# A change to a kernel

A Trainium2 kernel in raw Bass. Each change is traced through the code before it is run; then its result is given, and at the end why.

## The inputs

The reference program's inputs, by name, type and shape:

~~~text
x: float32 [4, 512, 256]
ctx_1024: float32 [4, 512, 256]
L0_xattn_Wq: float32 [256, 256]
L0_xattn_bq: float32 [256]
L0_xattn_Wk: float32 [256, 256]
L0_xattn_bk: float32 [256]
L0_xattn_Wv: float32 [256, 256]
L0_xattn_bv: float32 [256]
L0_xattn_Wo: float32 [256, 256]
L0_xattn_bo: float32 [256]
L0_ffn_gate_w: float32 [8, 256]
L0_ffn_gate_b: float32 [8]
L0_ffn_w0: float32 [8, 512, 256]
L0_ffn_b0: float32 [8, 512]
L0_ffn_w1: float32 [8, 512, 256]
L0_ffn_b1: float32 [8, 512]
L0_ffn_w2: float32 [8, 256, 512]
L0_ffn_b2: float32 [8, 256]
~~~

## The kernel

This version passes the check below. Parts that the changes do not touch are left out, as marked.

~~~python
from contextlib import ExitStack
import concourse.bass as bass
from concourse import mybir
P = 128
ALU = mybir.AluOpType
ACT = mybir.ActivationFunctionType
F32 = mybir.dt.float32
F32R = mybir.dt.float32r
BF16 = mybir.dt.bfloat16
I32 = mybir.dt.int32
U32 = mybir.dt.uint32
AX_X = mybir.AxisListType.X
B, L, D = 4, 512, 256
H, HD = 16, 16
E, FH = 8, 512
TOPK = 3
HALF = L // 2
DT = D // P
TILES = B * L // P
TPB = L // P
NPAIR = B * H
EPS = 1e-5
KINDS = 4
# ... lines 24 to 34 stand in the diff
C_TABS = C_INV + KINDS * 256
C_ID = 0
C_IND = C_ID + P
C_TRI = C_IND + 16
C_ONE = C_TRI + P
C_IOTA = C_ONE + P
C_PART = C_IOTA + P
C_THR = C_PART + 1
C_TILE = C_THR + TILES
C_ROW = C_TILE + TILES
C_END = C_ROW + 1
def build(nc, x, ctx_in, wqkvo, bqk, bvo, gate_w, gate_b, w_01, w_2, b_ffn, tabs, const, out):
    with ExitStack() as ctx:
        def sem(name):
            return ctx.enter_context(nc.semaphore(name))
        KB16 = TILES * D * 4
        AT_WH, AT_WL, AT_W2 = 0, E * W01 * 4, 2 * E * W01 * 4
        AT_C, AT_F = AT_WH + E * W01 * 2, AT_WH + E * W01 * 2 + KB16
# ... lines 53 to 59 stand in the diff
        AT_CST = AT_BHOT + RING * P * 4
        AT_SMALL = (AT_CST + C_END * 4 + 31) // 32 * 32
        base = (nc.sbuf_base + 31) // 32 * 32
        def at(name, offset, shape, dt=F32):
            return nc.alloc_sbuf_tensor_at(name, shape, dt, offset=base + offset)
        small_at = [AT_SMALL]
        def small(name, shape, dt=F32):
            t = at(name, small_at[0], shape, dt)
            n = 4
            for m in shape[1:]:
                n *= m
            small_at[0] += (n + 31) // 32 * 32
            return t
        wh = at("wh", AT_WH, [P, E * W01], F32R)
        wl = at("wl", AT_WL, [P, E * W01], F32R)
        w2 = at("w2", AT_W2, [P, E * W2])
        tab = at("tab", AT_TABS, [P, C_TABS])
        cst = at("cst", AT_CST, [P, C_END])
# ... lines 78 to 81 left out
        before = cst[:, C_TRI:C_ONE]
        ones = cst[:, C_ONE:C_IOTA]
        iota = cst[:, C_IOTA:C_PART]
        part_no = cst[:, C_PART:C_THR]
        thresholds = cst[:, C_THR:C_TILE]
        tile_no = cst[:, C_TILE:C_ROW]
        bias_row = cst[:, C_ROW:C_END]
        w_att = at("w_att", AT_WATT, [P, 4, DT, D])
        wq, wk, wv, wo = (w_att[:, n] for n in range(4))
        gw = small("gw", [P, DT, E])
        gb = small("gb", [P, E])
        qk_bias = small("qk_bias", [P, 2, DT])
        v_bias = at("v_bias", AT_RT, [1, D])
        o_bias = at("o_bias", AT_RT + 1024, [P, D])
        pt = at("pt", AT_RT + 2048, [P, KINDS, NPAIR])
        w_t = at("w_t", AT_RT + 3072, [P, 4, NPAIR])
# ... lines 98 to 104 stand in the diff
        buf_f = at("buf_f", AT_F, [P, TILES * D])
        buf_g = at("buf_g", AT_G, [P, TILES * D])
        HALF_E = DT * FH
        EARLY = 4
        raw_a = [at(f"raw_a{n}", AT_G + n * HALF_E * 4, [P, HALF_E])[:, :] for n in range(4)]
# ... lines 110 to 116 stand in the diff
        q_spec = [buf_d[:, n * 2048:n * 2048 + 1024].rearrange("p (c f) -> p c f", c=DT) for n in range(2)]
        k_spec = [buf_d[:, n * 2048 + 1024:n * 2048 + 2048].rearrange("p (c f) -> p c f", c=DT) for n in range(2)]
# ... lines 119 to 121 left out
        uv_c = buf_f[:, :].rearrange("p (b o c d) -> p b o c d", b=B, o=2, c=2)
# ... lines 123 to 132 left out
        c_mask = buf_d[0:NPAIR, 4 * W_:4 * W_ + L]
        c_w = buf_d[0:NPAIR, 5 * W_:5 * W_ + L]
        w_uv = buf_d[0:NPAIR, 6 * W_:6 * W_ + L]
        top8 = small("top8", [P, 8])
        top3 = small("top3", [P, 8])
        t_neg = small("t_neg", [P, 4])
        t_exp = small("t_exp", [P, 4])
        nyq = small("nyq", [P, DT])
        stats = small("stats", [P, TILES, 6])
        moments = small("moments", [P, TILES, 2])
# ... lines 143 to 187 stand in the diff
        s_bias = sem("s_bias")
        s_prod, s_heads, s_pt = sem("s_prod"), sem("s_heads"), sem("s_pt")
        s_corr, s_ceo = sem("s_corr"), sem("s_ceo")
        s_neg, s_exp, s_wuv = sem("s_neg"), sem("s_exp"), sem("s_wuv")
        s_wtr, s_wt, s_wsp, s_wse, s_wtab = sem("s_wtr"), sem("s_wt"), sem("s_wsp"), sem("s_wse"), sem("s_wtab")
        s_yre, s_yim, s_vb = sem("s_yre"), sem("s_yim"), sem("s_vb")
# ... lines 194 to 209 stand in the diff
            n = [0]
            def link(ins):
                n[0] += 1
                ins.then_inc(step, 1)
                eng.wait_ge(step, n[0])
            return link
        N_C, N_X, N_QK = DT * B, 2 * DT * B, 4 * DT * B
        FILLS = N_QK + 2 * B
        @block.sync
# ... lines 219 to 227 stand in the diff
                sp.dma_start(raw_a[n % 4], w_01[n // 2][:, (n % 2) * HALF_E:(n % 2 + 1) * HALF_E]).then_inc(
                    s_raw[n % 4], 16)
            sp.wait_ge(s_lo, 2 * EARLY)
            sp.dma_start(bias_raw[0:E, :], b_ffn).then_inc(s_fb, 16)
            sp.dma_start(bias_raw[32:32 + E, :], b_ffn).then_inc(s_fb, 16)
            for n in range(2 * EARLY, 2 * E):
                m = n - 2 * EARLY
                if m == 0:
# ... lines 236 to 250 stand in the diff
            def split_lo(n, raw):
# ... lines 252 to 258 stand in the diff
                nc.gpsimd.tensor_tensor(uv_c[:, b, 1], lo, hi, ALU.subtract).then_inc(s_uvc, 1)
            pool.wait_ge(s_small, 16 * 5)
            nc.gpsimd.tensor_scalar(qk_bias[:, :, :], qk_bias[:, :, :], float(L), None, ALU.mult).then_inc(s_bias, 1)
            nc.gpsimd.tensor_scalar(v_bias[:, :], v_bias[:, :], float(L), None, ALU.mult).then_inc(s_bias, 1)
            for n in range(2 * EARLY):
                split_lo(n, raw_a[n % 4])
            pool.wait_ge(s_xn, B)
            for t in range(TILES):
                nc.gpsimd.tensor_tensor(xs[:, t, :], xs[:, t, :], o_bias[:, :], ALU.add).then_inc(s_xbo, 1)
# ... lines 268 to 285 left out
            def z_second(b):
                for jt in range(DT):
# ... lines 288 to 290 left out
                    nc.gpsimd.tensor_tensor(zt[:, jt, b, HALF:L], z[:, 0:HALF], z[:, HALF:L],
                                            ALU.subtract).then_inc(s_zt2, 1)
# ... lines 293 to 300 left out
            for n in range(2 * EARLY, 2 * E):
                split_lo(n, raw_b[n % 2])
            def gather(i):
                nc.gpsimd.indirect_dma_start(
# ... lines 305 to 319 stand in the diff
                    pool.wait_ge(s_sc, 16 * i)
                nc.gpsimd.indirect_dma_start(
                    out=out_rows, out_offset=bass.IndirectOffsetOnAxis(idx[:, 1, i:i + 1], axis=0),
                    in_=yb[i % RING], in_offset=None, bounds_check=B * L - 1, oob_is_err=False,
                    compute_op=ALU.add).then_inc(s_sc, 16)
# ... lines 325 to 334 stand in the diff
            act.dma_start(gw[:, :, :], gate_w.rearrange("(c p) e -> p c e", p=P)).then_inc(s_small, 16)
            act.dma_start(gb[:, :], gate_b.broadcast_to([P, E])).then_inc(s_small, 16)
            def copy(o, i):
                return nc.scalar.activation(o, i, ACT.Copy)
            def split_hi(n, raw, ready, count):
                act.wait_ge(ready, count)
                copy(wh[:, n * HALF_E:(n + 1) * HALF_E], raw[:, :]).then_inc(s_hi, 1)
# ... lines 342 to 346 left out
            def norm(n, src, dst, done):
                b = n % B
                act.wait_ge(s_rstd, n + 1)
                for t in range(b * TPB, (b + 1) * TPB):
                    ins = nc.scalar.activation(dst[:, t, 0:D], src[:, t, :], ACT.Identity,
                                               scale=rstd[:, t:t + 1], bias=nmr[:, t:t + 1])
                ins.then_inc(done, 1)
            def evacuate(n):
                act.wait_ge(s_fill, n + 1)
                bank = ps[n % 4]
                if n < N_C:
                    dst = c_spec[:, n % DT, n // DT, :]
# ... lines 359 to 365 stand in the diff
                    if b == 0 and m == 0:
                        act.wait_ge(s_uvx, 2 * B)
# ... lines 368 to 373 left out
                copy(dst, bank[:, :]).then_inc(s_evac, 1)
# ... lines 375 to 392 left out
            copy(pt[:, :, :].rearrange("p k n -> p (k n)"), ps[4][:, 0:KINDS * NPAIR]).then_inc(s_pt, 1)
            act.wait_ge(s_corr, 1)
            nc.scalar.activation(c_eo, ps[5][0:NPAIR, :], ACT.Copy, scale=1.0 / HD).then_inc(s_ceo, 1)
# ... lines 396 to 398 left out
            nc.scalar.activation(c_exp, corr[:, 0:L], ACT.Exp, bias=t_neg[0:NPAIR, 0:1]).then_inc(s_exp, 1)
# ... lines 400 to 405 left out
            copy(w_t[:, :, :].rearrange("p c n -> p (c n)"), ps[6][:, 0:4 * NPAIR]).then_inc(s_wt, 1)
            act.wait_ge(s_wsp, 1)
            copy(w_spec[:, :, :].rearrange("p k n -> p (k n)"), ps[7][:, 0:KINDS * NPAIR]).then_inc(s_wse, 1)
            def z_out(b):
                for n in range(b * DT, (b + 1) * DT):
# ... lines 411 to 414 left out
                    copy(z_tmp[n % 4], ps[n % 4][:, :]).then_inc(s_zc, 1)
            def gate_out(b):
                for n in (2 * b, 2 * b + 1):
                    act.wait_ge(s_gt, n + 1)
                    if n == 0:
                        act.wait_ge(s_lo, 2 * EARLY)
                    if n >= 2:
                        act.wait_ge(s_lg, n - 1)
                    copy(gate_t[:, n % 2].rearrange("p c t -> p (c t)"), ps[n % 2][:, :]).then_inc(s_gtc, 1)
# ... lines 424 to 427 left out
            norm(B, xs, xn2, s_xn2)
            for b in range(1, B):
                root(B + b)
# ... lines 431 to 476 stand in the diff
                for n in range(RING):
                    step(i0 + n, n)
            for n in range(RING):
                step(BLOCKS - RING + n, n, ahead=RING - n)
        @block.vector
        def _(dve):
            link = chain(dve, v_step)
            tt, ts = nc.vector.tensor_tensor, nc.vector.tensor_scalar
            def ln_stats(b, src):
# ... lines 486 to 492 left out
                ts(var[:, c], moments[:, c, 1], EPS, None, ALU.add).then_inc(s_var, 1)
            def ln_scale(n):
# ... lines 495 to 498 left out
                link(tt(ltmp[:, c], rstd[:, c], rstd[:, c], ALU.mult))
                link(tt(ltmp[:, c], ltmp[:, c], var[:, c], ALU.mult))
                link(ts(ltmp[:, c], ltmp[:, c], -0.5, 1.5, ALU.mult, ALU.add))
                link(tt(rstd[:, c], rstd[:, c], ltmp[:, c], ALU.mult))
                nc.vector.scalar_tensor_tensor(out=nmr[:, c], in0=moments[:, c, 0], scalar=-1.0,
                                               in1=rstd[:, c], op0=ALU.mult, op1=ALU.mult).then_inc(s_rstd, 1)
            def uv(b):
                dve.wait_ge(s_xn, b + 1)
                lo, hi = xn[:, b * TPB:b * TPB + 2, :], xn[:, b * TPB + 2:b * TPB + 4, :]
# ... lines 508 to 513 stand in the diff
                if b:
                    ln_scale(b - 1)
                if b > 1:
                    uv(b - 2)
            ln_scale(B - 1)
            uv(B - 2)
            uv(B - 1)
# ... lines 521 to 552 left out
            ts(t_neg[0:NPAIR, 0:1], top8[0:NPAIR, 0:1], -1.0, None, ALU.mult).then_inc(s_neg, 1)
# ... lines 554 to 561 left out
            tt(w_uv[:, 0:HALF], c_w[:, 0:HALF], c_w[:, HALF:L], ALU.add).then_inc(s_wuv, 1)
            tt(w_uv[:, HALF:L], c_w[:, 0:HALF], c_w[:, HALF:L], ALU.subtract).then_inc(s_wuv, 1)
# ... lines 564 to 592 left out
            def z_first(b):
                for jt in range(DT):
# ... lines 595 to 597 left out
                    tt(zt[:, jt, b, 0:HALF], z[:, 0:HALF], z[:, HALF:L], ALU.add).then_inc(s_zt, 1)
            def residual(b):
                for m in range(2):
# ... lines 601 to 603 left out
                    tt(v, v, ps[4 + n % 4][:, :], ALU.add).then_inc(s_x1, 1)
                dve.wait_ge(s_x1, 2 * (b + 1))
# ... lines 606 to 626 left out
            for r in (0, 32):
                ins = nc.vector.tensor_copy(bias_hi[r:r + E, :], bias_raw[r:r + E, :])
# ... lines 629 to 634 stand in the diff
                return a.unsqueeze(2).broadcast_to([P, TILES, E])
            def over_t(a):
                return a.unsqueeze(1).broadcast_to([P, TILES, E])
            dve.wait_ge(s_lg, TILES // 2)
            link(tt(te(lg), te(ps[2][:, 0:TILES * E]), over_t(gb[:, :]), ALU.add))
            for src, mask, k in ((lg, m1, 0), (lg2, m2, 1)):
                link(nc.vector.tensor_reduce(r16[:, k, :], te(src), AX_X, ALU.max))
                link(tt(te(rtmp), te(src), over_e(r16[:, k, :]), ALU.is_equal))
                link(nc.vector.scalar_tensor_tensor(out=te(cand), in0=te(rtmp), scalar=-float(E),
                                                    in1=over_t(iota[:, 0:E]), op0=ALU.mult, op1=ALU.add))
                link(nc.vector.tensor_reduce(r16[:, 4 + k, :], te(cand), AX_X, ALU.min))
                link(tt(te(mask), te(cand), over_e(r16[:, 4 + k, :]), ALU.is_equal))
                if k == 0:
                    link(nc.vector.scalar_tensor_tensor(out=lg2, in0=mask, scalar=PAD, in1=lg,
                                                        op0=ALU.mult, op1=ALU.add))
            tt(r16[:, 2, :], r16[:, 1, :], r16[:, 0, :], ALU.subtract).then_inc(s_m12, 1)
            link(tt(rtmp, m1, m2, ALU.add))
            nc.vector.tensor_copy(cand, rtmp).then_inc(s_hot, 1)
            dve.wait_ge(s_rexp, 1)
# ... lines 654 to 664 stand in the diff
            link(nc.vector.tensor_copy(cum_a, ps[3][:, P:2 * P]))
            src, dst = cum_a, cum_b
            sh = 1
            while sh < TILES:
                w = sh * E
                nc.vector.tensor_copy(dst[:, 0:w], src[:, 0:w])
                link(tt(dst[:, w:], src[:, w:], src[:, 0:TILES * E - w], ALU.add))
# ... lines 672 to 693 left out
            nc.vector.tensor_copy(eb_i[:, :], eb[:, :]).then_inc(s_slot, 1)
            ts(e_hot[:, :], eb[:, :], bias_row, None, ALU.is_equal).then_inc(s_slot, 1)
            link(tt(rank, rank, src, ALU.add))
            link(tt(rank, rank, tot, ALU.subtract))
            link(nc.vector.scalar_tensor_tensor(out=te(rank), in0=over_t(r8[:, 3, :]), scalar=float(P),
                                                in1=te(rank), op0=ALU.mult, op1=ALU.add))
            for k, mask in enumerate((m1, m2)):
                link(tt(rtmp, mask, rank, ALU.mult))
                link(nc.vector.tensor_reduce(slot_f[:, k * TILES:(k + 1) * TILES], te(rtmp), AX_X, ALU.add))
            link(nc.vector.tensor_copy(slot_i[:, 0, :], slot_f[:, :]))
# ... lines 704 to 755 stand in the diff
            for n in range(RING):
                step(BLOCKS - RING + n, n, ahead=RING - n)
        @block.tensor
        def _(pe):
            mm = nc.tensor.matmul
            fills = [0]
            def fill_start():
                if fills[0] >= 4:
                    pe.wait_ge(s_evac, fills[0] - 3)
# ... lines 765 to 773 stand in the diff
                            for c in range(2):
# ... lines 775 to 783 stand in the diff
                    for jt in range(DT):
                        pe.wait_ge(s_prod, 2 * DT * b + DT * r + jt + 1)
                        for o in range(2):
                            k = 2 * o + r
                            dst = ps[4][:, k * NPAIR + b * H + jt * 8:k * NPAIR + b * H + jt * 8 + 8]
# ... lines 789 to 794 stand in the diff
                        bank = fill_start()
                        for dt in range(DT):
                            ins = mm(bank[:, :], w[:, dt, jt * P:(jt + 1) * P], spec[:, dt, b, :],
                                     start=(dt == 0), stop=(dt == DT - 1))
                        ins.then_inc(s_fill, 1)
                if b:
# ... lines 801 to 806 stand in the diff
                             start=(r == 0), stop=(r == 1))
            ins.then_inc(s_corr, 1)
            for b in range(B):
                for o in range(2):
                    bank = fill_start()
                    for r in range(2):
                        k = 2 * o + r
                        for dt in range(DT):
                            ins = mm(bank[:, r * 256:(r + 1) * 256], c_spec[:, dt, b, k * P:(k + 1) * P],
# ... lines 816 to 842 left out
            def out_proj(b):
                pe.wait_ge(s_zt, DT * (b + 1))
                pe.wait_ge(s_zt2, DT * (b + 1))
                for m in range(2):
# ... lines 847 to 849 left out
                    if n >= 4:
                        pe.wait_ge(s_x1, n - 3)
                    for t in range(2):
                        for jt in range(DT):
                            at = (2 * m + t) * P
# ... lines 855 to 871 left out
            for n in range(TILES // 2):
                pe.wait_ge(s_xn2, n // 2 + 1)
                if n >= 2:
                    pe.wait_ge(s_gtc, n - 1)
                for t in range(2):
                    for c in range(DT):
                        ins = nc.tensor.transpose(ps[n % 2][:, (t * DT + c) * P:(t * DT + c + 1) * P],
                                                  xn2[:, 2 * n + t, c * P:(c + 1) * P], ident)
                ins.then_inc(s_gt, 1)
                if n:
                    gate_rows(n - 1)
            gate_rows(TILES // 2 - 1)
# ... lines 884 to 896 stand in the diff
                    pe.wait_ge(s_xtc, i)
                for c in range(DT):
                    ins = nc.tensor.transpose(ps[4][:, c * P:(c + 1) * P], xg[n][:, c * P:(c + 1) * P], ident)
                ins.then_inc(s_xtp, 1)
            def hidden(half, n, bank, e, done):
                mm(bank[:, :], bhot[n][:, :], f_bias[:, half * FH:(half + 1) * FH], start=True, stop=False)
                for c in range(DT):
                    cols = bass.ds(e * W01 + (half * DT + c) * FH, FH)
                    mm(bank[:, :], xt_hi[:, c, :], wl[:, cols], start=False, stop=False)
                    mm(bank[:, :], xt_hi[:, c, :], wh[:, cols], start=False, stop=False)
                    ins = mm(bank[:, :], xt_lo[:, c, :], wh[:, cols], start=False, stop=(c == DT - 1))
                ins.then_inc(done, 1)
            def act_in(i, n):
                pe.wait_ge(s_act, i + 1)
# ... lines 911 to 924 stand in the diff
            def h1_part(i, n, e):
                pe.wait_ge(s_bh, i + 1)
                pe.wait_ge(s_xtc, i + 1)
                if not (isinstance(i, int) and i == 0):
                    pe.wait_ge(s_sil, i)
                hidden(1, n, ps[0], e, s_h1)
            def h0_part(i, n, e):
                if not (isinstance(i, int) and i == 0):
                    pe.wait_ge(s_act, i)
                hidden(0, n, ps[2], e, s_h0)
            def step(i, n, turn, ahead=RING):
                m, k = (n + 1) % RING, (n + 2) % RING
                if ahead > 1:
                    e = expert(i + 1)
                    h1_part(i + 1, m, e)
                act_in(i, n)
                if ahead > 1:
# ... lines 942 to 956 stand in the diff
                for n in range(RING):
                    step(i0 + n, n, i0 // RING)
            for n in range(RING):
                step(BLOCKS - RING + n, n, BLOCKS // RING - 1, ahead=RING - n)
_OUTS = [((B, L, D), "float32")]
def tables():
    import numpy as np
    c, tab = np.zeros((P, C_END)), np.zeros((P, C_TABS))
    f, t = np.arange(P), np.arange(HALF)
# ... lines 966 to 974 left out
    inv[0, 0] = 1.0 / L
    inv[1, 0] = alt / L
    tab[:, C_FWD:C_INV] = fwd.reshape(2, 2, P, 2 * P).transpose(2, 0, 1, 3).reshape(P, -1)
    tab[:, C_INV:C_TABS] = inv.transpose(1, 0, 2).reshape(P, -1)
    c[:, C_ID:C_IND] = np.eye(P)
    c[:, C_IND:C_IND + 8] = np.arange(P)[:, None] // HD == np.arange(8)[None]
    c[:, C_IND + 8:C_TRI] = -c[:, C_IND:C_IND + 8]
    c[:, C_TRI:C_ONE] = np.arange(P)[:, None] < np.arange(P)[None]
    c[:, C_ONE:C_IOTA] = 1
# ... lines 984 to 990 stand in the diff
def kernel(**inputs):
# ... lines 992 to 998 left out
    tabs, const = tables()
# ... lines 1000 to 1021 left out
~~~

## The check

Each version is built for the chip and then run in the instruction-level simulator with its race detector on. The run must end, and the outputs must be finite and agree with the reference within bounds. A version can fail by a data race, a semaphore race, a deadlock, NaN or inf, wrong values, a read of memory that it has not written, or a refusal by the build. The simulator fills memory that was never written with NaN and refuses most reads of bytes that still belong to an earlier tile.

## Change 1, to the kernel above

~~~diff
--- before.py
+++ after.py
@@ -24,11 +24,11 @@
 BLOCKS = (2 * B * L + E * (P - 1)) // P
 RING = 3
 BLOCKS_PAD = BLOCKS + 2
-ROW = D + E
 W01 = 2 * DT * FH
 W2 = (FH // P) * D
 BCOLS = 2 * FH + D
 FAR = 4096.0
+HOTS = 3
 PAD = -3.0e38
 C_FWD = 0
 C_INV = C_FWD + 4 * 256
@@ -53,7 +53,7 @@
         AT_D, AT_E = AT_WL + E * W01 * 2, AT_WL + E * W01 * 2 + KB16
         AT_XS, AT_G = AT_W2, AT_W2 + KB16
         AT_B = AT_W2 + E * W2 * 4
-        AT_TABS = AT_B + TILES * ROW * 4
+        AT_TABS = AT_B + TILES * D * 4
         AT_WATT = AT_TABS + C_TABS * 4
         AT_RT = AT_WATT + 4 * DT * D * 4
         AT_BHOT = AT_RT + 12 * TILES * E * 4
@@ -98,7 +98,7 @@
         w_spec = at("w_spec", AT_RT + 4096, [P, KINDS, NPAIR])
         w_re2 = at("w_re2", AT_RT + 5120, [P, 2, NPAIR])
         xs = at("xs", AT_XS, [P, TILES, D])
-        buf_b = at("buf_b", AT_B, [P, TILES * ROW])
+        buf_b = at("buf_b", AT_B, [P, TILES * D])
         buf_c = at("buf_c", AT_C, [P, TILES * D])
         buf_d = at("buf_d", AT_D, [P, TILES * D])
         buf_e = at("buf_e", AT_E, [P, TILES * D])
@@ -110,7 +110,7 @@
         raw_b = [at(f"raw_b{n}", AT_WATT + n * HALF_E * 4, [P, HALF_E])[:, :] for n in range(2)]
         xn = buf_b[:, 0:TILES * D].rearrange("p (t d) -> p t d", d=D)
         v_spec = buf_b[:, 0:B * KINDS * D].rearrange("p (b k j) -> p b k j", b=B, k=KINDS)
-        xn2 = buf_b[:, :].rearrange("p (t r) -> p t r", r=ROW)
+        xn2 = xn
         cs = buf_c[:, :].rearrange("p (t d) -> p t d", d=D)
         x_spec = buf_c[:, :].rearrange("p (c b f) -> p c b f", c=DT, b=B)
         uv_x = buf_d[:, :].rearrange("p (b o c d) -> p b o c d", b=B, o=2, c=2)
@@ -143,45 +143,52 @@
         ln = small("ln", [P, 5, TILES])
         var, sd, rstd, nmr, ltmp = (ln[:, n] for n in range(5))
         warm = small("warm", [P, 1])
-        rt = at("rt", AT_RT, [P, 12, TILES * E])
+        rt = at("rt", AT_RT, [P, 10, TILES * E])
         lg, lg2, m1, m2, cum_a, cum_b, tot, rank, rtmp, cand = (rt[:, n] for n in range(10))
-        r16 = small("r16", [P, 8, TILES])
+        r16 = small("r16", [P, 9, TILES])
         r8 = small("r8", [P, 6, E])
         nbt = small("nbt", [P, E * TILES])
         slot_f = small("slot_f", [P, 2 * TILES])
         slot_i = small("slot_i", [P, 3, 2 * TILES], I32)
-        slot_b = small("slot_b", [P, 2, 2 * TILES])
-        pos_hot = buf_g[:, 0:2 * TILES * P // 2].bitcast(BF16).rearrange("p (n s) -> p n s", s=P)
-        blk_hot = buf_g[:, TILES * P:TILES * P + 2 * TILES * 3 * BLOCKS // 2].bitcast(BF16).rearrange(
-            "p (n v s) -> p n v s", v=3, s=BLOCKS)
-        eb_t = buf_g[:, 0:BLOCKS_PAD * E]
+        slot_b = small("slot_b", [P, 2, 2 * TILES], BF16)
+        iota_b = small("iota_b", [P, P], BF16)
+        tile_b = small("tile_b", [P, TILES], BF16)
+        g_part = small("g_part", [P, HOTS, 2 * TILES], BF16)
+        g_rest = small("g_rest", [P, 2 * TILES])
+        NS = 2 * TILES
+        hots = at("hots", AT_B, [P, NS * (P + HOTS * BLOCKS)], BF16)
+        pos_hot = hots[:, 0:NS * P].rearrange("p (n s) -> p n s", s=P)
+        blk_hot = hots[:, NS * P:].rearrange("p (v n s) -> p v n s", v=HOTS, s=BLOCKS)
+        eb_t = buf_g[:, 2560:2560 + BLOCKS_PAD * E]
         eb = small("eb", [P, BLOCKS_PAD])
         eb_i = small("eb_i", [P, BLOCKS_PAD], I32)
         e_hot = small("e_hot", [P, BLOCKS_PAD])
         idx_f = small("idx_f", [P, 3, BLOCKS])
+        slot_gate = small("slot_gate", [P, BLOCKS_PAD])
         idx = small("idx", [P, 2, BLOCKS_PAD], I32)
         gate_t = buf_g[:, 0:1024].rearrange("p (n c t) -> p n c t", n=2, c=DT * 2)
         bias_raw = buf_g[0:64, 1024:1024 + BCOLS]
         bias_hi = at("bias_hi", AT_G + 4 * (1024 + BCOLS), [64, BCOLS], F32R)
         gate_w_of = [small(f"gate_w_of{n}", [P, 1]) for n in range(RING)]
-        ring = at("ring", AT_B, [P, RING * (FH + D + ROW) + FH])
-        sil = [ring[:, n * FH:(n + 1) * FH] for n in range(RING)]
-        act_t = ring[:, RING * FH:(RING + 1) * FH].rearrange("p (c t) -> p c t", c=FH // P)
-        YB_AT = (RING + 1) * FH
-        yb = [ring[:, YB_AT + n * D:YB_AT + (n + 1) * D] for n in range(RING)]
-        XG_AT = YB_AT + RING * D
-        xg = [ring[:, XG_AT + n * ROW:XG_AT + (n + 1) * ROW] for n in range(RING)]
+        sil = [at(f"sil{n}", AT_B + n * FH * 4, [P, FH])[:, :] for n in range(RING)]
+        act_hi = at("act_hi", AT_B + RING * FH * 4, [P, FH // P, P], F32R)
+        act_lo = at("act_lo", AT_B + (RING + 1) * FH * 4, [P, FH // P, P], F32R)
+        w2_hi = at("w2_hi", AT_B + (RING + 2) * FH * 4, [P, W2], F32R)
+        w2_lo = at("w2_lo", AT_RT, [P, W2], F32R)
+        xg = [at(f"xg{n}", AT_WATT + n * D * 4, [P, D])[:, :] for n in range(RING)]
+        yb = [at(f"yb{n}", AT_WATT + (RING + n) * D * 4, [P, D])[:, :] for n in range(RING)]
         xt_hi = at("xt_hi", AT_TABS, [P, DT, P], F32R)
         xt_lo = at("xt_lo", AT_TABS + D * 4, [P, DT, P], F32R)
         f_bias = at("f_bias", AT_TABS + 2 * D * 4, [P, BCOLS], F32R)
         bhot = [at(f"bhot{n}", AT_BHOT + n * P * 4, [P, P], F32R) for n in range(RING)]
-        xn2_dram = nc.dram_tensor("xn2_dram", [B * L, ROW], F32).ap()
+        xn2_dram = nc.dram_tensor("xn2_dram", [B * L, D], F32).ap()
         out_rows = out.rearrange("b l d -> (b l) d")
         ps = [ctx.enter_context(nc.psum_tensor(f"ps{n}", [P, 512], F32)) for n in range(8)]
+        s_fwd, s_inv = sem("s_fwd"), sem("s_inv")
         s_cst, s_watt, s_small, s_fb = sem("s_cst"), sem("s_watt"), sem("s_small"), sem("s_fb")
         s_x = [sem(f"s_xin{b}") for b in range(B)]
         s_c = [sem(f"s_cin{b}") for b in range(B)]
-        s_uvc, s_uvx = sem("s_uvc"), sem("s_uvx")
+        s_uvc0, s_uvc, s_uvx = sem("s_uvc0"), sem("s_uvc"), sem("s_uvx")
         s_xn, s_xbo = sem("s_xn"), sem("s_xbo")
         s_var, s_sd = sem("s_var"), sem("s_sd")
         s_fill, s_evac = sem("s_fill"), sem("s_evac")
@@ -194,16 +201,18 @@
         s_z, s_zc, s_zt, s_o, s_x1 = sem("s_z"), sem("s_zc"), sem("s_zt"), sem("s_o"), sem("s_x1")
         s_xn2, s_gt, s_gtc, s_lg = sem("s_xn2"), sem("s_gt"), sem("s_gtc"), sem("s_lg")
         s_m12, s_rexp, s_hot, s_rank = sem("s_m12"), sem("s_rexp"), sem("s_hot"), sem("s_rank")
-        s_wcol, s_rowd, s_outd = sem("s_wcol"), sem("s_rowd"), sem("s_outd")
+        s_rowd, s_outd = sem("s_rowd"), sem("s_outd")
         s_slot, s_idxp, s_idx = sem("s_slot"), sem("s_idxp"), sem("s_idx")
+        s_gparts, s_gp, s_gs = sem("s_gparts"), sem("s_gp"), sem("s_gs")
         v_step, p_step = sem("v_step"), sem("p_step")
         s_raw = [sem(f"s_raw{n}") for n in range(6)]
-        s_hi, s_lo, s_w2, s_xth, s_gate = sem("s_hi"), sem("s_lo"), sem("s_w2"), sem("s_xth"), sem("s_gate")
+        s_hi, s_lo, s_w2, s_xth = sem("s_hi"), sem("s_lo"), sem("s_w2"), sem("s_xth")
         s_rstd, s_warm, s_used, s_zt2 = sem("s_rstd"), sem("s_warm"), sem("s_used"), sem("s_zt2")
         s_xg = [sem(f"s_xg{n}") for n in range(RING)]
         s_xtp, s_xtc, s_bh = sem("s_xtp"), sem("s_xtc"), sem("s_bh")
         s_h1, s_h0, s_sil, s_act = sem("s_h1"), sem("s_h0"), sem("s_sil"), sem("s_act")
-        s_atp, s_atc, s_yp, s_yb = sem("s_atp"), sem("s_atc"), sem("s_yp"), sem("s_yb")
+        s_w2h, s_w2l, s_atp, s_ath, s_atl = sem("s_w2h"), sem("s_w2l"), sem("s_atp"), sem("s_ath"), sem("s_atl")
+        s_yp, s_yb = sem("s_yp"), sem("s_yb")
         s_sc = sem("s_sc")
         block = ctx.enter_context(nc.Block())
         def chain(eng, step):
@@ -219,9 +228,15 @@
         def _(sp):
             cv = ctx_in.rearrange("b (a p) d -> b p a d", p=P)
             xv = x.rearrange("b (a p) d -> b p a d", p=P)
-            for b in range(B):
-                sp.dma_start(cs[:, b * TPB:(b + 1) * TPB, :], cv[b]).then_inc(s_c[b], 16)
-                sp.dma_start(xs[:, b * TPB:(b + 1) * TPB, :], xv[b]).then_inc(s_x[b], 16)
+            for b in range(B + 1):
+                if b < B:
+                    sp.dma_start(cs[:, b * TPB:(b + 1) * TPB, :], cv[b]).then_inc(s_c[b], 16)
+                if b:
+                    sp.dma_start(xs[:, (b - 1) * TPB:b * TPB, :], xv[b - 1]).then_inc(s_x[b - 1], 16)
+            sp.dma_start(w_att[:, :, :, :].rearrange("p n c j -> p n (c j)"),
+                         wqkvo.rearrange("n p m -> p n m")).then_inc(s_watt, 16)
+            sp.dma_start(cst[:, :], const).then_inc(s_cst, 16)
+            sp.dma_start(tab[:, C_INV:C_TABS], tabs[:, C_INV:C_TABS]).then_inc(s_inv, 16)
             for n in range(2 * EARLY):
                 if n >= 4:
                     sp.wait_ge(s_lo, n - 3)
@@ -236,15 +251,18 @@
                     sp.wait_ge(s_o, TILES // 2)
                 if m == 2:
                     ov = out.rearrange("b (a p) d -> b p a d", p=P)
-                    for b in range(B):
-                        sp.wait_ge(s_x1, 2 * (b + 1))
-                        sp.dma_start(ov[b], xs[:, b * TPB:(b + 1) * TPB, :]).then_inc(s_outd, 16)
+                    nv = xn2_dram.rearrange("(b a p) d -> b p a d", b=B, p=P)
+                    for b in range(B + 1):
+                        if b < B:
+                            sp.wait_ge(s_x1, 2 * (b + 1))
+                            sp.dma_start(ov[b], xs[:, b * TPB:(b + 1) * TPB, :]).then_inc(s_outd, 16)
+                        if b:
+                            sp.wait_ge(s_xn2, b)
+                            sp.dma_start(nv[b - 1], xn2[:, (b - 1) * TPB:b * TPB, :]).then_inc(s_rowd, 16)
                 if m >= 2:
                     sp.wait_ge(s_lo, n - 1)
                 sp.dma_start(raw_b[m % 2], w_01[n // 2][:, (n % 2) * HALF_E:(n % 2 + 1) * HALF_E]).then_inc(
                     s_raw[4 + m % 2], 16)
-            sp.wait_ge(s_wcol, 1)
-            sp.dma_start(xn2_dram.rearrange("(t p) r -> p t r", p=P), xn2).then_inc(s_rowd, 16)
         @block.gpsimd
         def _(pool):
             link = chain(pool, p_step)
@@ -252,7 +270,7 @@
                 pool.wait_ge(s_hi, n + 1)
                 c = slice(n * HALF_E, (n + 1) * HALF_E)
                 nc.gpsimd.tensor_tensor(wl[:, c], raw[:, :], wh[:, c].bitcast(F32), ALU.subtract).then_inc(s_lo, 1)
-            for b in range(B):
+            for b in range(1, B):
                 pool.wait_ge(s_c[b], 16)
                 lo, hi = cs[:, b * TPB:b * TPB + 2, :], cs[:, b * TPB + 2:b * TPB + 4, :]
                 nc.gpsimd.tensor_tensor(uv_c[:, b, 0], lo, hi, ALU.add).then_inc(s_uvc, 1)
@@ -305,15 +323,15 @@
                     out=xg[i % RING], out_offset=None, in_=xn2_dram,
                     in_offset=bass.IndirectOffsetOnAxis(idx[:, 0, i:i + 1], axis=0)).then_inc(s_xg[i % RING], 16)
             pool.wait_ge(s_idx, 1)
-            pool.wait_ge(s_rowd, 16)
+            pool.wait_ge(s_rowd, 16 * B)
             for i in range(RING):
                 gather(i)
-            pool.wait_ge(s_gate, 1)
+            pool.wait_ge(s_xtp, 1)
             gather(RING)
             pool.wait_ge(s_outd, 16 * B)
             for i in range(BLOCKS):
                 if i + RING + 1 < BLOCKS:
-                    pool.wait_ge(s_gate, i + 2)
+                    pool.wait_ge(s_xtp, i + 2)
                     gather(i + RING + 1)
                 pool.wait_ge(s_yb, i + 1)
                 if i:
@@ -325,10 +343,7 @@
             pool.wait_ge(s_sc, 16 * BLOCKS)
         @block.scalar
         def _(act):
-            act.dma_start(tab[:, :], tabs).then_inc(s_cst, 16)
-            act.dma_start(cst[:, :], const).then_inc(s_cst, 16)
-            act.dma_start(w_att[:, :, :, :].rearrange("p n c j -> p n (c j)"),
-                          wqkvo.rearrange("n p m -> p n m")).then_inc(s_watt, 16)
+            act.dma_start(tab[:, 0:C_INV], tabs[:, 0:C_INV]).then_inc(s_fwd, 16)
             act.dma_start(qk_bias[:, :, :].rearrange("p n c -> p (n c)"), bqk).then_inc(s_small, 16)
             act.dma_start(v_bias[:, :], bvo[0:1, :]).then_inc(s_small, 16)
             act.dma_start(o_bias[:, :], bvo[1:2, :].broadcast_to([P, D])).then_inc(s_small, 16)
@@ -359,7 +374,8 @@
                 elif n < N_X:
                     m = n - N_C
                     if m == 0:
-                        act.wait_ge(s_uvc, 2 * B)
+                        act.wait_ge(s_uvc0, 2)
+                        act.wait_ge(s_uvc, 2 * (B - 1))
                     dst = x_spec[:, m % DT, m // DT, :]
                 elif n < N_QK:
                     b, m = divmod(n - N_X, 2 * DT)
@@ -431,46 +447,61 @@
                 if b > 1:
                     gate_out(b - 2)
                 norm(B + b, xs, xn2, s_xn2)
+            def late_hi(n):
+                split_hi(n, raw_b[n % 2], s_raw[4 + n % 2], 16 * ((n - 2 * EARLY) // 2 + 1))
+            late_hi(2 * EARLY)
             gate_out(B - 2)
+            late_hi(2 * EARLY + 1)
             gate_out(B - 1)
+            late_hi(2 * EARLY + 2)
+            act.wait_ge(s_outd, 16 * B)
+            act.dma_start(w2[:, 0:E * W2 // 2].rearrange("p (e w) -> p e w", w=W2),
+                          w_2[0:E // 2].rearrange("e p w -> p e w")).then_inc(s_w2, 16)
+            late_hi(2 * EARLY + 3)
             warm_up(ACT.Exp, 3)
             act.wait_ge(s_m12, 1)
             nc.scalar.activation(r16[:, 3, :], r16[:, 2, :], ACT.Exp).then_inc(s_rexp, 1)
             warm_up(ACT.Silu, 4)
-            for n in range(2 * EARLY, 2 * E):
-                split_hi(n, raw_b[n % 2], s_raw[4 + n % 2], 16 * ((n - 2 * EARLY) // 2 + 1))
-            def xt_out(i, n):
-                e = act.value_load(eb_i[0:1, bass.ds(i, 1)], min_val=0, max_val=E - 1)
+            for n in range(2 * EARLY + 4, 2 * E):
+                late_hi(n)
+            act.wait_ge(s_slot, 2)
+            act.dma_start(w2[:, E * W2 // 2:].rearrange("p (e w) -> p e w", w=W2),
+                          w_2[E // 2:E].rearrange("e p w -> p e w")).then_inc(s_w2, 16)
+            def xt_out(i):
                 act.wait_ge(s_xtp, i + 1)
                 copy(xt_hi[:, :, :].rearrange("p c t -> p (c t)"), ps[4][:, 0:D]).then_inc(s_xth, 1)
-                if not (isinstance(i, int) and i < RING):
-                    act.wait_ge(s_yb, i - RING + 1)
-                copy(gate_w_of[n][:, :], xg[n][:, bass.ds(D + e, 1)]).then_inc(s_gate, 1)
+            def w2_high(i):
+                e = act.value_load(eb_i[0:1, bass.ds(i, 1)], min_val=0, max_val=E - 1)
+                if not (isinstance(i, int) and i == 0):
+                    act.wait_ge(s_yp, i)
+                copy(w2_hi[:, :], w2[:, bass.ds(e * W2, W2)]).then_inc(s_w2h, 1)
             def silu(i, n):
                 act.wait_ge(s_h1, i + 1)
                 nc.scalar.activation(sil[n], ps[0][:, :], ACT.Silu).then_inc(s_sil, 1)
+            def act_high(i):
+                act.wait_ge(s_atp, i + 1)
+                copy(act_hi[:, :, :].rearrange("p c t -> p (c t)"), ps[5][:, :]).then_inc(s_ath, 1)
             def y_out(i, n):
                 act.wait_ge(s_yp, i + 1)
-                act.wait_ge(s_gate, i + 1)
-                nc.scalar.activation(yb[n], ps[6][:, 0:D], ACT.Copy, scale=gate_w_of[n][:, :]).then_inc(s_yb, 1)
-            act.wait_ge(s_outd, 16 * B)
-            act.dma_start(w2[:, 0:E * W2 // 2].rearrange("p (e w) -> p e w", w=W2),
-                          w_2[0:E // 2].rearrange("e p w -> p e w")).then_inc(s_w2, 16)
-            act.wait_ge(s_idxp, 1)
-            act.dma_start(w2[:, E * W2 // 2:].rearrange("p (e w) -> p e w", w=W2),
-                          w_2[E // 2:E].rearrange("e p w -> p e w")).then_inc(s_w2, 16)
-            act.wait_ge(s_slot, 2)
-            xt_out(0, 0)
+                nc.scalar.activation(yb[n], ps[6][:, 0:D], ACT.Copy,
+                                     scale=slot_gate[:, bass.ds(i, 1)]).then_inc(s_yb, 1)
+            xt_out(0)
+            act.wait_ge(s_gs, 1)
             silu(0, 0)
-            xt_out(1, 1)
+            act.wait_ge(s_w2, 32)
+            w2_high(0)
+            xt_out(1)
             def step(i, n, ahead=RING, reused=True):
                 if ahead > 1:
                     silu(i + 1, (n + 1) % RING)
+                act_high(i)
                 if ahead > 2:
-                    xt_out(i + 2, (n + 2) % RING)
+                    xt_out(i + 2)
                 if reused:
                     act.wait_ge(s_sc, 16 * (i + 1 - RING))
                 y_out(i, n)
+                if ahead > 1:
+                    w2_high(i + 1)
             for n in range(RING):
                 step(n, n, reused=False)
             with act.Fori(RING, BLOCKS - RING, RING) as i0:
@@ -508,6 +539,9 @@
                 tt(uv_x[:, b, 0], lo, hi, ALU.add).then_inc(s_uvx, 1)
                 tt(uv_x[:, b, 1], lo, hi, ALU.subtract).then_inc(s_uvx, 1)
             nc.vector.memset(warm[:, :], 0.0).then_inc(s_warm, 1)
+            dve.wait_ge(s_c[0], 16)
+            tt(uv_c[:, 0, 0], cs[:, 0:2, :], cs[:, 2:4, :], ALU.add).then_inc(s_uvc0, 1)
+            tt(uv_c[:, 0, 1], cs[:, 0:2, :], cs[:, 2:4, :], ALU.subtract).then_inc(s_uvc0, 1)
             for b in range(B):
                 dve.wait_ge(s_x[b], 16)
                 ln_stats(b, xs)
@@ -629,6 +663,28 @@
             link(ins)
             nc.vector.tensor_copy(f_bias[0:E, :], bias_hi[0:E, :])
             link(tt(f_bias[32:32 + E, :], bias_raw[32:32 + E, :], bias_hi[32:32 + E, :].bitcast(F32), ALU.subtract))
+            def bias_hot(i, n):
+                if not (isinstance(i, int) and i < RING):
+                    dve.wait_ge(s_yp, i - RING + 1)
+                ts(bhot[n][:, :], ones, e_hot[:, bass.ds(i, 1)], None, ALU.mult).then_inc(s_bh, 1)
+            def xt_low(i):
+                dve.wait_ge(s_xth, i + 1)
+                tt(xt_lo[:, :, :].rearrange("p c t -> p (c t)"), ps[4][:, 0:D],
+                   xt_hi[:, :, :].rearrange("p c t -> p (c t)").bitcast(F32), ALU.subtract).then_inc(s_xtc, 1)
+            def gate(i, n):
+                dve.wait_ge(s_sil, i + 1)
+                dve.wait_ge(s_h0, i + 1)
+                tt(sil[n], sil[n], ps[2][:, :], ALU.mult).then_inc(s_act, 1)
+            def w2_low(i):
+                e = dve.value_load(eb_i[0:1, bass.ds(i, 1)], min_val=0, max_val=E - 1)
+                dve.wait_ge(s_w2h, i + 1)
+                tt(w2_lo[:, :], w2[:, bass.ds(e * W2, W2)], w2_hi[:, :].bitcast(F32), ALU.subtract).then_inc(s_w2l, 1)
+            def act_low(i):
+                dve.wait_ge(s_ath, i + 1)
+                tt(act_lo[:, :, :].rearrange("p c t -> p (c t)"), ps[5][:, :],
+                   act_hi[:, :, :].rearrange("p c t -> p (c t)").bitcast(F32), ALU.subtract).then_inc(s_atl, 1)
+            nc.vector.tensor_copy(iota_b[:, :], iota)
+            nc.vector.tensor_copy(tile_b[:, :], tile_no)
             def te(a):
                 return a.rearrange("p (t e) -> p t e", e=E)
             def over_e(a):
@@ -654,11 +710,6 @@
             link(ts(r16[:, 4, :], r16[:, 3, :], 1.0, None, ALU.add))
             link(nc.vector.reciprocal(r16[:, 5, :], r16[:, 4, :]))
             link(tt(r16[:, 6, :], r16[:, 3, :], r16[:, 5, :], ALU.mult))
-            tt(te(cum_a), te(m1), over_e(r16[:, 5, :]), ALU.mult)
-            link(tt(te(cum_b), te(m2), over_e(r16[:, 6, :]), ALU.mult))
-            dve.wait_ge(s_xn2, B)
-            tt(xn2[:, :, D:ROW], te(cum_a), te(cum_b), ALU.add).then_inc(s_wcol, 1)
-            dve.wait_ge(s_wcol, 1)
             dve.wait_ge(s_rank, 1)
             nc.vector.tensor_copy(rank, ps[3][:, 0:P])
             nc.vector.tensor_copy(tot, ps[3][:, P:2 * P])
@@ -704,52 +755,53 @@
             nc.vector.tensor_single_scalar(slot_i[:, 1, :], slot_i[:, 0, :], 7, ALU.arith_shift_right)
             link(nc.vector.tensor_single_scalar(slot_i[:, 2, :], slot_i[:, 0, :], P - 1, ALU.bitwise_and))
             link(nc.vector.tensor_copy(slot_b[:, :, :], slot_i[:, 1:3, :]))
-            NS = 2 * TILES
-            link(tt(blk_hot[:, :, 0, :], slot_b[:, 0, :].unsqueeze(2).broadcast_to([P, NS, BLOCKS]),
-                    iota[:, 0:BLOCKS].unsqueeze(1).broadcast_to([P, NS, BLOCKS]), ALU.is_equal))
-            ts(blk_hot[:, :, 1, :], blk_hot[:, :, 0, :], part_no, None, ALU.mult)
+            dve.wait_ge(s_rowd, 16 * B)
+            hot = blk_hot[:, 2]
+            link(tt(hot, slot_b[:, 0, :].unsqueeze(2).broadcast_to([P, NS, BLOCKS]),
+                    iota_b[:, 0:BLOCKS].unsqueeze(1).broadcast_to([P, NS, BLOCKS]), ALU.is_equal))
+            ts(blk_hot[:, 0], hot, part_no, None, ALU.mult)
             for k in range(2):
                 sl = slice(k * TILES, (k + 1) * TILES)
-                tt(blk_hot[:, sl, 2, :], blk_hot[:, sl, 0, :],
-                   tile_no.unsqueeze(2).broadcast_to([P, TILES, BLOCKS]), ALU.mult)
-            for k in range(2):
-                sl = slice(k * TILES, (k + 1) * TILES)
+                tt(blk_hot[:, 1, sl], hot[:, sl],
+                   tile_b[:, :].unsqueeze(2).broadcast_to([P, TILES, BLOCKS]), ALU.mult)
                 tt(pos_hot[:, sl, :], slot_b[:, 1, sl].unsqueeze(2).broadcast_to([P, TILES, P]),
-                   iota.unsqueeze(1).broadcast_to([P, TILES, P]), ALU.is_equal).then_inc(s_slot, 1)
+                   iota_b[:, :].unsqueeze(1).broadcast_to([P, TILES, P]), ALU.is_equal).then_inc(s_slot, 1)
             nc.vector.memset(idx[:, :, BLOCKS:BLOCKS_PAD], 0)
+            nc.vector.memset(slot_gate[:, BLOCKS:BLOCKS_PAD], 0)
+            link(nc.vector.tensor_copy(g_part[:, 0, :], r16[:, 5:7, :].rearrange("p k t -> p (k t)")))
+            link(tt(g_rest[:, :], r16[:, 5:7, :].rearrange("p k t -> p (k t)"), g_part[:, 0, :], ALU.subtract))
+            link(nc.vector.tensor_copy(g_part[:, 1, :], g_rest[:, :]))
+            link(tt(g_rest[:, :], g_rest[:, :], g_part[:, 1, :], ALU.subtract))
+            link(nc.vector.tensor_copy(g_part[:, 2, :], g_rest[:, :]))
             dve.wait_ge(s_idxp, 1)
-            link(nc.vector.tensor_copy(idx_f[:, :, :].rearrange("p v s -> p (v s)"), ps[3][:, 0:3 * BLOCKS]))
-            link(nc.vector.scalar_tensor_tensor(out=idx_f[:, 1, :], in0=idx_f[:, 2, :], scalar=float(P),
-                                                in1=idx_f[:, 1, :], op0=ALU.mult, op1=ALU.add))
-            nc.vector.tensor_copy(idx[:, 0, 0:BLOCKS], idx_f[:, 1, :])
-            link(ts(idx_f[:, 0, :], idx_f[:, 0, :], -FAR, FAR, ALU.mult, ALU.add))
-            link(tt(idx_f[:, 1, :], idx_f[:, 1, :], idx_f[:, 0, :], ALU.add))
-            nc.vector.tensor_copy(idx[:, 1, 0:BLOCKS], idx_f[:, 1, :]).then_inc(s_idx, 1)
-            def bias_hot(i, n):
-                ts(bhot[n][:, :], ones, e_hot[:, bass.ds(i, 1)], None, ALU.mult).then_inc(s_bh, 1)
-            def xt_low(i):
-                dve.wait_ge(s_xth, i + 1)
-                tt(xt_lo[:, :, :].rearrange("p c t -> p (c t)"), ps[4][:, 0:D],
-                   xt_hi[:, :, :].rearrange("p c t -> p (c t)").bitcast(F32), ALU.subtract).then_inc(s_xtc, 1)
-            def gate(i, n):
-                dve.wait_ge(s_sil, i + 1)
-                dve.wait_ge(s_h0, i + 1)
-                tt(sil[n], sil[n], ps[2][:, :], ALU.mult).then_inc(s_act, 1)
-            def act_out(i, n):
-                dve.wait_ge(s_atp, i + 1)
-                nc.vector.tensor_copy(act_t.rearrange("p c t -> p (c t)"), ps[5][:, :]).then_inc(s_atc, 1)
+            ts(idx_f[:, 0, :], ps[3][:, BLOCKS:2 * BLOCKS], float(P), -float(P), ALU.mult, ALU.add)
+            link(nc.vector.tensor_copy(idx_f[:, 2, :], ps[3][:, 0:BLOCKS]))
+            link(tt(idx_f[:, 0, :], idx_f[:, 0, :], idx_f[:, 2, :], ALU.add))
+            ts(idx[:, 0, 0:BLOCKS], idx_f[:, 0, :], 0.0, None, ALU.max).then_inc(s_idx, 1)
+            link(ts(idx_f[:, 1, :], idx_f[:, 0, :], 0.0, FAR, ALU.is_lt, ALU.mult))
+            tt(idx[:, 1, 0:BLOCKS], idx_f[:, 1, :], idx_f[:, 0, :], ALU.add).then_inc(s_idx, 1)
+            for v in range(HOTS):
+                tt(blk_hot[:, v], hot, g_part[:, v, :].unsqueeze(2).broadcast_to([P, NS, BLOCKS]),
+                   ALU.mult).then_inc(s_gparts, 1)
             bias_hot(0, 0)
             xt_low(0)
+            bias_hot(1, 1)
+            dve.wait_ge(s_gp, 1)
+            nc.vector.tensor_reduce(slot_gate[:, 0:BLOCKS],
+                                    ps[3][:, 0:HOTS * BLOCKS].rearrange("p (v s) -> p s v", v=HOTS),
+                                    AX_X, ALU.add).then_inc(s_gs, 1)
             gate(0, 0)
-            bias_hot(1, 1)
+            w2_low(0)
             xt_low(1)
             def step(i, n, ahead=RING):
-                act_out(i, n)
+                act_low(i)
                 if ahead > 1:
                     gate(i + 1, (n + 1) % RING)
                 if ahead > 2:
                     bias_hot(i + 2, (n + 2) % RING)
                     xt_low(i + 2)
+                if ahead > 1:
+                    w2_low(i + 1)
             with dve.Fori(0, BLOCKS - RING, RING) as i0:
                 for n in range(RING):
                     step(i0 + n, n)
@@ -765,9 +817,12 @@
                 bank = ps[fills[0] % 4]
                 fills[0] += 1
                 return bank
-            def spectra(uv, ready):
+            def spectra(uv, ready, first_apart):
                 for b in range(B):
-                    pe.wait_ge(ready, 2 * (b + 1))
+                    if first_apart and b == 0:
+                        pe.wait_ge(s_uvc0, 2)
+                    else:
+                        pe.wait_ge(ready, 2 * (b if first_apart else b + 1))
                     for dt in range(DT):
                         bank = fill_start()
                         for o in range(2):
@@ -775,9 +830,9 @@
                                 ins = mm(bank[:, o * 256:(o + 1) * 256], uv[:, b, o, c, dt * P:(dt + 1) * P],
                                          fwd[:, o, c, :], start=(c == 0), stop=(c == 1))
                         ins.then_inc(s_fill, 1)
-            pe.wait_ge(s_cst, 32)
-            spectra(uv_c, s_uvc)
-            spectra(uv_x, s_uvx)
+            pe.wait_ge(s_fwd, 16)
+            spectra(uv_c, s_uvc, True)
+            spectra(uv_x, s_uvx, False)
             pe.wait_ge(s_watt, 16)
             def heads(b):
                 for r in range(2):
@@ -789,6 +844,7 @@
                             ins = mm(dst, prod[b % 2][:, jt, k, :], head_sum[:, 0:8], start=True, stop=True)
                 ins.then_inc(s_heads, 1)
             pe.wait_ge(s_evac, N_X)
+            pe.wait_ge(s_cst, 16)
             for b in range(B):
                 for w, spec in ((wk, c_spec), (wq, x_spec)):
                     for jt in range(DT):
@@ -801,6 +857,7 @@
                     heads(b - 1)
             heads(B - 1)
             pe.wait_ge(s_pt, 1)
+            pe.wait_ge(s_inv, 16)
             for o in range(2):
                 for r in range(2):
                     ins = mm(ps[5][0:NPAIR, o * 256:(o + 1) * 256], pt[:, 2 * o + r, :], inv[:, 2 * o + r, :],
@@ -884,13 +941,18 @@
             pe.wait_ge(s_hot, 1)
             mm(ps[3][:, 0:P], before, cand, start=True, stop=True)
             mm(ps[3][:, P:2 * P], ones, cand, start=True, stop=True).then_inc(s_rank, 1)
-            NS = 2 * TILES
             for n in range(NS):
                 if n % TILES == 0:
                     pe.wait_ge(s_slot, 3 + n // TILES)
-                ins = mm(ps[3][:, 0:3 * BLOCKS], pos_hot[:, n, :], blk_hot[:, n].rearrange("p v s -> p (v s)"),
+                ins = mm(ps[3][:, 0:2 * BLOCKS], pos_hot[:, n, :], blk_hot[:, 0:2, n, :],
                          start=(n == 0), stop=(n == NS - 1))
             ins.then_inc(s_idxp, 1)
+            def slot_gates():
+                pe.wait_ge(s_gparts, HOTS)
+                for n in range(NS):
+                    ins = mm(ps[3][:, 0:HOTS * BLOCKS], pos_hot[:, n, :], blk_hot[:, :, n, :],
+                             start=(n == 0), stop=(n == NS - 1))
+                ins.then_inc(s_gp, 1)
             def xt_in(i, n, rows):
                 pe.wait_ge(s_xg[n], rows)
                 if not (isinstance(i, int) and i == 0):
@@ -911,14 +973,17 @@
                 for c in range(FH // P):
                     ins = nc.tensor.transpose(ps[5][:, c * P:(c + 1) * P], sil[n][:, c * P:(c + 1) * P], ident)
                 ins.then_inc(s_atp, 1)
-            def y_in(i, n, e):
+            def y_in(i, n):
                 if not (isinstance(i, int) and i == 0):
                     pe.wait_ge(s_yb, i)
                 mm(ps[6][:, 0:D], bhot[n][:, :], f_bias[:, 2 * FH:BCOLS], start=True, stop=False)
-                pe.wait_ge(s_atc, i + 1)
+                pe.wait_ge(s_atl, i + 1)
+                pe.wait_ge(s_w2l, i + 1)
                 for c in range(FH // P):
-                    ins = mm(ps[6][:, 0:D], act_t[:, c, :], w2[:, bass.ds(e * W2 + c * D, D)],
-                             start=False, stop=(c == FH // P - 1))
+                    cols = slice(c * D, (c + 1) * D)
+                    mm(ps[6][:, 0:D], act_hi[:, c, :], w2_lo[:, cols], start=False, stop=False)
+                    mm(ps[6][:, 0:D], act_hi[:, c, :], w2_hi[:, cols], start=False, stop=False)
+                    ins = mm(ps[6][:, 0:D], act_lo[:, c, :], w2_hi[:, cols], start=False, stop=(c == FH // P - 1))
                 ins.then_inc(s_yp, 1)
             def expert(i):
                 return pe.value_load(eb_i[0:1, bass.ds(i, 1)], min_val=0, max_val=E - 1)
@@ -942,15 +1007,15 @@
                     h0_part(i + 1, m, e)
                 if ahead > 2:
                     xt_in(i + 2, k, 16 * (turn + (2 if n + 2 >= RING else 1)))
-                y_in(i, n, expert(i))
-            pe.wait_ge(s_lo, 2 * E)
+                y_in(i, n)
             pe.wait_ge(s_slot, 2)
             xt_in(0, 0, 16)
+            slot_gates()
+            pe.wait_ge(s_lo, 2 * E)
             e = expert(0)
             h1_part(0, 0, e)
             h0_part(0, 0, e)
             xt_in(1, 1, 16)
-            pe.wait_ge(s_w2, 32)
             for n in range(RING):
                 step(n, n, 0)
             with pe.Fori(RING, BLOCKS - RING, RING) as i0:
@@ -984,7 +1049,7 @@
     c[:, C_IOTA:C_PART] = np.arange(P)[None]
     c[:, C_PART] = np.arange(P)
     c[:, C_THR:C_TILE] = np.arange(TILES)[None] * P
-    c[:, C_TILE:C_ROW] = np.arange(TILES)[None]
+    c[:, C_TILE:C_ROW] = np.arange(TILES)[None] + 1
     c[:, C_ROW] = -1
     c[0:E, C_ROW] = c[32:32 + E, C_ROW] = np.arange(E)
     return tab.astype(np.float32), c.astype(np.float32)
~~~

### Trace

1. The hunks in order.
- Constants: ROW goes, HOTS=3. AT_B shrinks from 16·264·4 to 16·256·4 = 16384 B. buf_b follows, and xn2 becomes xn.
- Tables: rt has 10 rows. New are bf16 slot_b, iota_b, tile_b, g_part, and g_rest, slot_gate. hots is bf16 at AT_B, and eb_t moves to buf_g 2560.
- sil, act_hi, act_lo, w2_hi are at AT_B, w2_lo at AT_RT, xg and yb at AT_WATT. New semaphores are s_fwd, s_inv, s_uvc0, s_gparts, s_gp, s_gs, s_w2h, s_w2l, s_ath, s_atl. s_wcol, s_gate, s_atc go.
- SP: loads reordered, per-batch xn2 stores added on s_rowd.
- Pool: uv_c from batch 1; gathers paced by s_xtp.
- ACT: late_hi interleaved, w2 loads earlier, w2_high and act_high added.
- DVE: uv_c batch 0, new index arithmetic, gate parts, w2_low, act_low.
- PE: split waits, two bf16 one-hot products (ps[3]), three-term y_in (ps[6]).
- Table: tile_no holds tile+1.

2. Sizes. BLOCKS = 5112//128 = 39, BLOCKS_PAD = 41, NS = 32. hots is 32·(128+117)·2 = 15680 B, under 16384. sil takes 0–6144, act_hi 6144–8192, act_lo 8192–10240, w2_hi 10240–14336, so all stay in AT_B. w2_lo takes 4096 B of AT_RT, rows 0–7; `cand`, which PE reads, is row 9.
Total of the printed allocations: fixed regions 131072+32768+16384+8192+8192+6144+1536+2248 = 206536, rounded to 206560. Printed small tiles add 5984 (`small` counts four bytes even for bf16), giving 212544. Against about 212,800 B (224 KiB less 16 KiB) about 300 B remain. Left-out lines may allocate more and the allocator's base is not printed, so this stays a small risk.

3. Early waits. s_uvc0 reaches 2 on DVE and s_uvc reaches 6 on Pool. `spectra` asks for 2 on s_uvc0, then 2·b = 2, 4, 6. x_spec overwrites cs after both totals. cst is awaited before `heads`, inv before its first printed product, fwd before spectra. Each has one DMA of 16. This closes.

4. Does late_hi deadlock with SP? late_hi(8) needs raw_b[0], issued after s_o = 8. SP at m=2 waits s_x1 up to 8 and s_xn2 up to 4, and ACT has issued all norms before late_hi(8). n=10 then needs s_lo 9, which follows s_hi 9. late_hi(10), (11) follow in the same way. No cycle appears.
wh's second half overlays buf_c and buf_f. The wait for s_raw[4] carries s_o = 8, so the printed attention products are finished.

5. w2 loads. The first half overwrites xs: s_outd 64 covers the stores. ACT's own norm reads are covered since gate_out(3) waits s_gt 8, which PE gives after s_xn2 4. The second half overwrites buf_g, including eb_t and bias_hi. `act.wait_ge(s_slot, 2)` follows eb's uses and earlier bias reads on DVE; pos_hot no longer lives there. eb_t at 2560–2888 overlaps bias_hi, whose reads end at an earlier linked instruction. Closed.

6. hots replaces xn2 in AT_B. DVE waits s_rowd 64 for the stores; PE's transposes precede s_lg. The values are exact in bf16: part up to 127, tile+1 up to 16, block up to 38. For a used slot 128·(tile+1)−128+part is the row. For an empty one it is −128: the gather index becomes 0 by max, the scatter index 4096−128 = 3968, above 2047 and dropped.
`blk_hot[:, 0:2, n, :]` has 2·39 elements for ps[3][:, 0:78]. The nested free dimension is an ordinary pattern; the Trainium skill gives no rule that flattening is needed.

7. Gate parts: v=0 and 1 are written before `hot` (v=2) multiplies itself in place. s_idxp protects the overwritten PE operands. PE rewrites ps[3] only after s_gparts 3, which follows DVE's reads. ACT's first sil write waits s_gs, after PE has finished with hots. Closed by `act.wait_ge(s_gs, 1)`.

8. Is scatter's idx[:, 1] ready when Pool waits only s_idx 1? Scatter 0 waits s_yb 1, from y_out(0), from y_in(0), which waits s_atl 1. DVE issues act_low(0) after the second s_idx increment. Ordered.

9. Block loop. i=0: y_in waits s_atl 1 and s_w2l 1. w2_high(1) waits s_yp 1, then w2_low(1) waits s_w2h 2. i=20: bias_hot(22) waits s_yp 20; y_in(20) waits s_w2l 21, which w2_high(20) allowed after s_yp 20. i=38: ahead=1, no next copy is made and y_in(38) waits 39 of each. ACT runs xt_out(i+2) before y_out(i), PE runs xt_in(i+2) before y_in(i), DVE runs xt_low(i+2) before w2_low(i+1): the orders agree. At DVE's first looped bias_hot the wait is 2−3+1 = 0, satisfied. No deadlock.

10. xg and yb now lie on raw_b. raw_b[0] is bytes 0–4096 of AT_WATT and raw_b[1] 4096–8192; xg is 0–3072, yb 3072–6144. yb's first write follows s_yp, and PE awaited `s_lo, 2 * E` before any y_in, so it is safe.
And xg? The last reader of raw_b[0] is Pool's split_lo(14): `nc.gpsimd.tensor_tensor(wl[:, c], raw[:, :], ...).then_inc(s_lo, 1)`. ACT's read is covered, as Pool waits s_hi 15 and 16. Then Pool waits `s_idx, 1` and `s_rowd, 16 * B` and issues gather(0..2), whose DMA writes bytes 0–3072.

11. Does either wait imply s_lo 15? s_rowd finishes inside SP's m=2 trip, when only s_lo up to 8 has been demanded. s_idx comes from DVE after s_idxp from PE; `pe.wait_ge(s_lo, 2 * E)` now stands after xt_in(0), and DVE's printed routing waits on neither split_lo(14) nor split_lo(15). SP's load of n=15 asks only s_lo 14. So Pool's read in split_lo(14) and the gather's write share only Pool's issue order. Baseline put xg in AT_B, away from raw_b.

12. Is issue order enough? The Trainium skill's GPSIMD page says that a core starts the next Pool instruction once its own share is done while others may still be working, and that completion gates only what waits on the semaphore. Its DMA page has a pair of the cores write the descriptors. Neither page says that a gather waits until cores 2–7 have read raw_b[0]. In time the split probably ends earlier, since routing is long, but nothing printed orders it. A detector that credits Pool with finishing earlier reads before a DMA it issues would accept it.

13. Weighing. Loop, index arithmetic and gate parts close. The earliest fault found is the write of xg[0] over raw_b[0] against split_lo(14), unordered except by Pool's queue; the tight space total ranks below it. The forecast is a data race, with a real chance of passing if the detector takes Pool's program order as sufficient.

Verdict before the run: it fails with a data race (chance of passing: 45 in 100).

### Result

The version failed with a data race.

~~~text
RaceCondition: Single-core race (core 0)
WRITE(xg0_115) without proper synchronization with prior op READ(raw_b0_75) which is Pool instruction #76, but this WRITE is only synchronized with Pool instructions through #75. The current op is SDMA packets on SWDGE queue 0 (qPoolDynamic) engines 0,1,2,3,4,5,6,7,8,9,10,11,12,13,14,15 (#0 on engine 0).
Prior Instruction I-300 :  PL TensorTensor wait:S[s_hi]>=15 out=[dt.float32r@wl_50_set+14336:[[16384, 128], [1, 1024]]] in=[dt.float32@raw_b0_75_set:[[1024, 128], [1, 1024]], dt.float32@wh_49_set+14336:[[16384, 128], [1, 1024]]] op=AluOpType.subtract  update:S[s_lo]++1
Current Instruction I-307 :  PL DMACopy out=[dt.float32@xg0_115_set:[[256, 128], [1, 256]]] in=[dt.float32@xn2_dram_set:[[256, 2048], [1, 256]], dt.int32@idx_103_set:[[82, 128], [1, 1]], R[Pool_last_index_305]] queue=qPoolDynamic mode=Copy oob_is_err=True cce_op=AluOpType.bypass single_packet=False ant_dge_precooked=False  update:S[s_xg0]+=16
~~~

## Trying a fix

Steps 10 to 12 found this fault. Pool instruction #76 is the `split_lo(14)` read of raw_b0 (`s_hi` 15), and the `xg0` write is known ordered only through #75. The repair must supply completion of both final splits before `gather(0)`.

~~~diff
--- before.py
+++ after.py
@@ -325,4 +325,5 @@
             pool.wait_ge(s_idx, 1)
             pool.wait_ge(s_rowd, 16 * B)
+            pool.wait_ge(s_lo, 2 * E)
             for i in range(RING):
                 gather(i)
~~~

Each of the 16 `split_lo` calls adds one to `s_lo`, so Pool's wait for 2 * E covers every `raw_b` read before any gather. All 16 are issued earlier on Pool and need nothing from the gathers, so no deadlock arises. ACT's reads are covered through `s_hi`, and the first `yb` write through PE's own `s_lo` wait. No space is added. A second fault in left-out lines or in the final numbers remains possible, but the printed block loop closes. Chance of passing: 84 in 100.

The patched version passed the check.

The pass confirms that Pool's wait on `s_lo` removes the reported race and that no further fault shows in the simulator; the patched version was not run on a chip. It cures the fault. But "both final splits" is too much: `xg` ends at byte 3072 of AT_WATT, inside `raw_b[0]`, so 2 * E - 1 already covers `split_lo(14)`. Waiting for 2 * E gives up the first gathers' overlap with `split_lo(15)`.

## Why change 1 failed

The Trainium skill's GPSIMD page gives the rule: completion gates only what waits on an instruction's semaphore, and a core begins the next Pool instruction on finishing its own share. Before the change `xg` lay in AT_B, apart from `raw_b`, so separate bytes protected the gather.

Whether on a chip the gather's writes could start while cores still read `raw_b[0]`, and corrupt `wl`, nothing shown here settles.

The trace in hindsight. The forecast was right. Steps 10 to 12 decided it and named the exact pair, `split_lo(14)` against gather 0. Step 12's doubt, whether the detector takes Pool's issue order as sufficient, is settled: it does not. Step 2's space doubt is settled too, since the kernel was built; its total covered only the printed allocations.

The failing run stopped before any scatter. The patched version ran to the end with `idx[:, 1]` ordered as step 8 describes, and steps 7 and 9, on the gate parts and the block loop, held as well.

To carry over. When a DMA destination is moved onto a buffer that the same Pool queue still reads with compute, look, between that reader and the DMA, for an explicit drain or for a wait that is ordered after that reader's completion, for example on its own semaphore or through a chain of waits on other engines; queue order alone does not supply it.
